# A change to a kernel

A Trainium2 kernel in raw Bass. Each change is traced through the code before it is run; then its result is given, and at the end why.

## The inputs

From the reference program:

~~~python
kernel_name = 'mk_decoder_postln_d1_seqx_r8_75a005'
~~~

The reference program's inputs, by name, type and shape:

~~~text
x: float32 [32, 64, 256]
ctx_2048: float32 [32, 64, 256]
L0_attn_Wq: float32 [256, 2048]
L0_attn_bq: float32 [2048]
L0_attn_Wc: float32 [256, 1]
L0_attn_bc: float32 [1]
L0_attn_Wk: float32 [256, 128]
L0_attn_bk: float32 [128]
L0_attn_Wv: float32 [256, 128]
L0_attn_bv: float32 [128]
L0_attn_Wlk: float32 [256, 2048]
L0_attn_blk: float32 [2048]
L0_attn_Wlv: float32 [256, 2048]
L0_attn_blv: float32 [2048]
L0_attn_qn_w: float32 [128]
L0_attn_kn_w: float32 [128]
L0_attn_sink_k: float32 [16, 128]
L0_attn_sink_v: float32 [16, 128]
L0_attn_Wo: float32 [2048, 256]
L0_attn_bo: float32 [256]
L0_xattn_Wh: float32 [2, 128, 128]
L0_xattn_wg_w: float32 [256, 256]
L0_xattn_wo_w: float32 [256, 256]
L0_xattn_gn_gamma: float32 [256]
L0_xattn_gn_beta: float32 [256]
L0_ffn_Wr: float32 [8, 256]
L0_ffn_Wg: float32 [8, 176, 256]
L0_ffn_Wu: float32 [8, 176, 256]
L0_ffn_Wd: float32 [8, 256, 176]
L0_ffn_Wsg: float32 [352, 256]
L0_ffn_Wsu: float32 [352, 256]
L0_ffn_Wsd: float32 [256, 352]
~~~

## The kernel

This version passes the check below. Parts that the changes do not touch are left out, as marked.

~~~python
from contextlib import ExitStack
import numpy as np
import concourse.bass as bass
from concourse import mybir
F32 = mybir.dt.float32
F32R = mybir.dt.float32r
BF16 = mybir.dt.bfloat16
U32 = mybir.dt.uint32
I32 = mybir.dt.int32
ALU = mybir.AluOpType
ACT = mybir.ActivationFunctionType
AX_X = mybir.AxisListType.X
P = 128
B, S, D = 32, 64, 256
TOK = B * S
TILES = TOK // P
KD = D // P
NH, HD = 16, 128
G = 4
ST = NH // G
STEPS = TILES * ST
GW = G * HD
BLK = 16
NC = S // BLK
NE_ = B * NC
# ... lines 26 to 31 left out
RH = D // HD
NE, EF, SF = 8, 176, 352
# ... lines 34 to 36 left out
CH = 4
CHUNKS = TILES // CH
CT = CH * P
PARTS = 3
# ... lines 41 to 47 stand in the diff
CW_BANKS = (4, 5, 6, 7, 0, 2, 1, 4)
EH = EF // 2
# ... lines 50 to 55 left out
XD = D + 2
# ... lines 57 to 64 left out
def wait(eng, sem, value):
    if not (isinstance(value, int) and value <= 0):
        eng.wait_ge(sem, value)
def carry(nc, stats):
    nc.vector.tensor_copy(stats[:, 101:102], stats[:, 0:1])
def program(nc, a, out, scratch):
    with ExitStack() as ctx:
        def sb(name, shape, dt=F32):
# ... lines 73 to 85 stand in the diff
            "rot_c": sb("rot_c", [P, 2, HD]),
            "rot_s": sb("rot_s", [P, 2, ROT]),
            "ckT": sb("ckT", [P, NE_]),
            "sink_rows": sb("sink_rows", [P, D]),
            "stats": sb("stats", [P, 128]),
            "w_parts": sb("w_parts", [P, CT], BF16),
            "wds_raw": sb("wds_raw", [P, 2, D]),
# ... lines 93 to 100 stand in the diff
        mem["routed_rows"] = routed_rows
        mem["cleared"] = ctx.enter_context(nc.semaphore("cleared"))
        mem["bo_loaded"] = ctx.enter_context(nc.semaphore("bo_loaded"))
        mem["sinks_placed"] = ctx.enter_context(nc.semaphore("sinks_placed"))
        mem["scattered"] = [ctx.enter_context(nc.semaphore(f"scattered{f}")) for f in range(CHUNKS)]
# ... lines 106 to 120 stand in the diff
def prologue(nc, a, scratch, mem, banks):
    w_split, wo, ident = mem["w_split"], mem["wo"], mem["ident"]
    arena = mem["arena"]
    prod = mem["qk_bias"][:, :, :].rearrange("p i n -> p (i n)")
    raw = [arena[:, 0:4096], arena[:, 4096:8192], arena[:, 0:4096]]
# ... lines 126 to 128 left out
    late = arena[:, KEPT0:ARENA]
# ... lines 130 to 146 left out
    bv_c = late[:, 2528:2529]
    bc_b = late[:, 2529:2530]
    logit = late[:, 2530:2546]
    weight = late[:, 2546:2562]
    one = [late[:, 2562 + i:2563 + i] for i in range(6)]
    mask = late[:, 2568:2568 + G * NK]
# ... lines 153 to 159 stand in the diff
            mem["used"].append(handle.num)
            return handle
# ... lines 162 to 181 left out
        def _(sp):
            sp.dma_start(x_blk, a["x"].rearrange("(e r) d -> e r d", r=BLK)).then_inc(loaded_blk, 16)
            sp.dma_start(x_t, a["xT"].rearrange("(k p) n -> p k n", p=P)[:, :, 0:P]).then_inc(x_loaded, 16)
            sp.dma_start(wo[:, :, :], a["Wo"].rearrange("(h p) n -> p h n", p=P)).then_inc(loaded_wo, 16)
# ... lines 186 to 193 left out
            for g in range(ST):
                for i, name in enumerate(("bq", "blk")):
                    sp.dma_start(mem["qk_bias"][:, i, g * GW:(g + 1) * GW],
                                 a[name][:, g * GW:(g + 1) * GW].partition_broadcast(P)).then_inc(mem["bias_loaded"][min(g, 1)], 16)
        @block.scalar
        def _(act):
            act.dma_start(wc_b, a["Wc"].partition_broadcast(P)).then_inc(loaded_blk, 16)
            act.dma_start(bc_b, a["bc"].partition_broadcast(P)).then_inc(loaded_blk, 16)
            for dst, src in ((sink_vT, a["sink_vT"]), (blvT, a["blvT"])):
                act.dma_start(dst, src).then_inc(loaded_sink, 16)
            act.dma_start(ident[:, :], a["ident"]).then_inc(ident_loaded, 16)
            act.dma_start(whT, a["WhT"].rearrange("h e d -> e h d")).then_inc(whT_loaded, 16)
            def high(i, k):
                src, hi, _ = halves_of(i, k)
                nc.scalar.activation(hi, src, ACT.Copy).then_inc(split_hi, 1)
# ... lines 209 to 216 stand in the diff
                             (wv6, a["Wv"].rearrange("(k p) n -> p k n", p=P)),
                             (bk_b, a["bk"].partition_broadcast(P)), (bv_c, a["bvT"])):
                act.dma_start(dst, src).then_inc(loaded_entry_w, 16)
            for dst, src in ((cos_e, a["cos_entry"]), (sin_e, a["sin_entry"]),
                             (cos_t, a["cos_token"]), (sin_t, a["sin_token"]),
                             (norm_w[:, 0, :], a["qn_w"].partition_broadcast(P)),
                             (norm_w[:, 1, :], a["kn_w"].partition_broadcast(P)), (mask, a["mask"])):
                act.dma_start(dst, src).then_inc(loaded_const, 16)
# ... lines 225 to 231 left out
            nc.scalar.activation(entryT, banks[0][:, 0:KD * P].rearrange("p (k e) -> p k e", k=KD),
                                 ACT.Copy).then_inc(entryT_copied, 1)
            act.wait_ge(cv_raw, 1)
            nc.scalar.activation(cvT, banks[2][:, 0:P], ACT.Identity, bias=bv_c).then_inc(cvT_done, 1)
            for i in (0, 2):
                act.wait_ge(cw_ready, i + 1)
                nc.scalar.activation(cw[:, 2 * i * D:2 * (i + 1) * D], banks[CW_BANKS[i]][:, :], ACT.Copy,
                                     scale=0.5).then_inc(cw_by_act, 1)
            act.wait_ge(loaded_raw[2], 16)
            high(2, 0)
            for i in (4, 6):
                act.wait_ge(cw_ready, i + 1)
                nc.scalar.activation(cw[:, 2 * i * D:2 * (i + 1) * D], banks[CW_BANKS[i]][:, :], ACT.Copy,
                                     scale=0.5).then_inc(cw_by_act, 1)
        @block.gpsimd
        def _(pool):
# ... lines 248 to 254 left out
            pool.dma_start(mem["sink_rows"][SINK0 + NH:SINK0 + SINKS, :], a["bo"]).then_inc(bo_loaded, 16)
# ... lines 256 to 258 left out
            nc.gpsimd.tensor_scalar(sink_l[:, SINK0:SINK0 + (lw + 1) * (NH - 1) + 1:lw + 1], sink_vT, 0.5, None,
                                    ALU.mult).then_inc(pool_own, 1)
            pool.wait_ge(pool_own, 5)
            nc.gpsimd.tensor_scalar(sink_l[:, lw - 1::lw], blvT, 0.5, None, ALU.mult).then_inc(sink_l_ready, 1)
            pool.wait_ge(x_loaded, 16)
            nc.gpsimd.tensor_copy(mem["x_parts"][:, 0], x_t).then_inc(pool_own, 1)
# ... lines 265 to 267 left out
            nc.gpsimd.tensor_scalar(one[1], one[0], 1.0 / HD, RMS_EPS, ALU.mult, ALU.add).then_inc(pool_own, 1)
# ... lines 269 to 271 left out
        def _(dve):
# ... lines 273 to 291 left out
            def low(i, k):
                src, hi, lo = halves_of(i, k)
# ... lines 294 to 301 left out
                nc.vector.scalar_tensor_tensor(out=mem["rot_c"][:, i, :], in0=cos_t, scalar=float(HD) ** 0.5,
                                               in1=norm_w[:, i, :], op0=ALU.mult, op1=ALU.mult)
# ... lines 304 to 338 left out
            nc.vector.tensor_tensor(rows, banks[3][SINK0:SINK0 + SINKS, 0:D], rows, ALU.add).then_inc(sink_rows_done, 1)
# ... lines 340 to 345 left out
        def _(pe):
# ... lines 347 to 373 left out
            for i in range(NH // 2):
# ... lines 375 to 378 left out
                nc.tensor.matmul(banks[CW_BANKS[i]][:, :], cvT, wo[:, 2 * i:2 * i + 2, :], start=True, stop=True).then_inc(cw_ready, 1)
            pe.wait_ge(sink_rows_done, 1)
            pe.wait_ge(ck_ready, 1)
            nc.tensor.transpose(banks[3][:, D:D + P], ck_rot, ident[:, :]).then_inc(ck_turned, 1)
# ... lines 383 to 390 left out
def store_cw(eng, scratch, mem, half):
# ... lines 392 to 394 left out
    for c in range(NC):
        eng.dma_start(to[c, :, cols, :], cw[c::NC, cols, :]).then_inc(mem["cw_stored"], 16)
def attention(nc, a, scratch, mem, banks):
    cursor = [0]
    def carve(n):
        cursor[0] += n
        return mem["arena"][:, cursor[0] - n:cursor[0]]
    wv_raw = mem["arena"][:, 0:KD * NH * HD].rearrange("p (k n) -> p k n", k=KD)
    v_sb = [carve(GW) for _ in range(ST)]
# ... lines 404 to 414 stand in the diff
    rot_part = carve(2 * G * ROT)
# ... lines 416 to 428 stand in the diff
    ss, inv = stats[:, 8:16], stats[:, 16:24]
    mx, sums, rsums = stats[:, 24:32], stats[:, 32:40], stats[:, 40:48]
# ... lines 431 to 433 left out
    bank_q, bank_k, bank_v, bank_t0, bank_t1, bank_s, bank_p, bank_o = banks
    with ExitStack() as ctx:
        def sem(name):
            handle = ctx.enter_context(nc.semaphore(name))
            mem["used"].append(handle.num)
            return handle
        q_proj, k_proj, v_proj = sem("q_proj"), sem("k_proj"), sem("v_proj")
        q_biased, k_biased, v_copied = sem("q_biased"), sem("k_biased"), sem("v_copied")
        summed_sq, ms_ready, inv_ready = sem("summed_sq"), sem("ms_ready"), sem("inv_ready")
        cos_part, sin_part, rotated, normed = sem("cos_part"), sem("sin_part"), sem("rotated"), sem("normed")
        q_turned, k_turned, qT_copied, kT_copied = sem("q_turned"), sem("k_turned"), sem("qT_copied"), sem("kT_copied")
        ck_placed, scored, maxed, s_shifted = sem("ck_placed"), sem("scored"), sem("maxed"), sem("s_shifted")
        exped, e_summed, e_recip, probs = sem("exped"), sem("e_summed"), sem("e_recip"), sem("probs")
        p_turned, pT_copied, ctx_ready, ctx_copied = sem("p_turned"), sem("pT_copied"), sem("ctx_ready"), sem("ctx_copied")
        x_loaded, res_loaded, cw_loaded = sem("x_loaded"), sem("res_loaded"), sem("cw_loaded")
        x_high, x_split = sem("x_high"), sem("x_split")
        pc_turned, pcT_copied, o_ready = sem("pc_turned"), sem("pcT_copied"), sem("o_ready")
# ... lines 451 to 456 stand in the diff
        def has(s0, g, lag):
            return not isinstance(s0, int) or 0 <= s0 + g - lag < STEPS
        def tiles(eng, tile):
            tile(0, 0)
            tile(1, ST)
            with eng.Fori(2, TILES) as t:
# ... lines 463 to 465 left out
        def _(sp):
# ... lines 467 to 469 left out
            def at(view, t):
                return view[t] if isinstance(t, int) else view[bass.ds(t, 1)][0]
            def tokens(t):
                wait(sp, x_split, t - 1)
                sp.dma_start(x_t, at(xT, t)).then_inc(x_loaded, 16)
            def rest(t):
                wait(sp, h_summed, t)
# ... lines 477 to 505 stand in the diff
                wait(pe, free, s)
                n = 0
                for k in range(KD):
                    for xs, part in ((x_hi, 0), (x_lo, 0), (x_hi, 1)):
                        last = nc.tensor.matmul(bank[:, :], xs[:, k, :], w_split[:, i, part, k, g * GW:(g + 1) * GW],
# ... lines 511 to 513 left out
            def tile(t, s0):
                for g in range(ST):
                    s = s0 + g
                    if isinstance(t, int) and t == 0 and g == 2:
# ... lines 518 to 540 stand in the diff
                            nc.tensor.matmul(bank_o[:, 0:D], pcT, cw_t, start=False, stop=False)
                            nc.tensor.matmul(bank_o[:, 0:D], sinkT[SINK0:SINK0 + SINKS, :],
                                             mem["sink_rows"][SINK0:SINK0 + SINKS, :], start=False,
                                             stop=True).then_inc(o_ready, 1)
                    if has(s0, g, 3):
# ... lines 546 to 552 left out
                        if g == 2:
                            nc.tensor.transpose(bank_p[0:PC + NH, 256:256 + P], p_comp, ident[:, :]).then_inc(pc_turned, 1)
                    if has(s0, g, 2):
                        wait(pe, s_shifted, s - 2)
                        wait(pe, kT_copied, s - 1)
                        wait(pe, qT_copied, s - 1)
# ... lines 559 to 570 left out
                    if has(s0, g, 3):
                        wait(pe, pT_copied, s - 2)
                        wait(pe, v_copied, s - 2)
                        wait(pe, qT_copied, min(s - 1, STEPS) if isinstance(s, int) else s - 1)
# ... lines 575 to 584 left out
            pe.wait_ge(kT_copied, STEPS)
            keep_running(nc, mem, bank_t1, 55)
        @block.scalar
        def _(act):
            def tile(t, s0):
# ... lines 590 to 602 stand in the diff
                            wait(act, pc_turned, t)
                        wait(act, ctx_ready, s - 3)
                        if isinstance(t, int) and t == 0 and g == 3:
                            act.wait_ge(zeroed, 5)
                        src = bank_p[:, 0:256].rearrange("p (a q) -> p a q", a=2)
# ... lines 608 to 612 left out
                        if g == 2:
                            wait(act, o_ready, t - 1)
                            for b in range(2):
                                nc.scalar.activation(pcT[b * PC:(b + 1) * PC, b * S:(b + 1) * S],
                                                     bank_p[0:PC, 256 + b * S:256 + (b + 1) * S], ACT.Copy)
                            nc.scalar.activation(sinkT[SINK0:SINK0 + NH, :], bank_p[PC:PC + NH, 256:256 + P],
                                                 ACT.Copy).then_inc(pcT_copied, 1)
                    if has(s0, g, 2):
                        wait(act, s_shifted, s - 1)
# ... lines 622 to 628 stand in the diff
                        for h in range(2 * G):
                            if h == G:
                                wait(act, k_biased, s + 1)
                            last = nc.scalar.activation(squares[:, h * HD:(h + 1) * HD], qk_b[:, h * HD:(h + 1) * HD], ACT.Square,
                                                        accum_out=ss[:, h:h + 1])
# ... lines 634 to 639 stand in the diff
        def _(dve):
            nc.vector.memset(pT, 0.0).then_inc(zeroed, 1)
            nc.vector.memset(pcT, 0.0).then_inc(zeroed, 1)
            nc.vector.memset(sinkT[SINK0:P, :], 1.0).then_inc(zeroed, 1)
            def wv_down(k, c0, c1):
                return nc.vector.tensor_tensor(w_split[:, 2, 1, k, c0:c1], wv_raw[:, k, c0:c1],
                                               w_split[:, 2, 0, k, c0:c1].bitcast(F32), ALU.subtract).then_inc(wv_split, 1)
            wv_down(0, 0, NH * HD)
            def split(t):
                wait(dve, x_loaded, t * 16)
                wait(dve, v_proj, t * ST)
                nc.vector.tensor_copy(x_hi, x_t).then_inc(x_high, 1)
                wait(dve, x_high, t)
                nc.vector.tensor_tensor(x_lo, x_t, x_hi.bitcast(F32), ALU.subtract).then_inc(x_split, 1)
            def tile(t, s0):
                for g in range(ST):
# ... lines 656 to 658 left out
                    if has(s0, g, 1):
                        r = rot[(g + 1) % 2]
                        wait(dve, cos_part, s)
                        wait(dve, sin_part, s)
                        rr = heads(r, 2 * G)[:, :, 0:ROT]
                        nc.vector.tensor_tensor(rr, rr, heads(rot_part, 2 * G), ALU.add).then_inc(rotated, 1)
# ... lines 665 to 670 stand in the diff
                        wait(dve, h_stats, t)
                        carry(nc, stats)
                        nc.vector.bn_aggr(mv, bn).then_inc(h_mv, 1)
                    if has(s0, g, 2):
# ... lines 675 to 681 left out
                        nc.vector.tensor_tensor(shifted[:, :, S:NK], sc[:, :, S:NK], over(mx[:, G:2 * G], NC + 1),
                                                ALU.subtract).then_inc(s_shifted, 1)
                    if has(s0, g, 0):
                        if isinstance(t, int) and t == 0 and g < 2:
                            dve.wait_ge(bias_loaded[g], 32 if g == 0 else 32 * (ST - 1))
                        wait(dve, summed_sq, s)
                        wait(dve, sin_part, s)
# ... lines 689 to 694 left out
                    if has(s0, g, 2):
# ... lines 696 to 703 left out
                        nc.vector.tensor_tensor(heads(p_loc, G), e_sb[:, :, 0:S], over(rsums[:, 0:G], S), ALU.mult)
                        if gg == 0:
                            wait(dve, pc_turned, t)
                        nc.vector.tensor_tensor(p_comp[:, gg * G * NC:(gg + 1) * G * NC].rearrange("p (h c) -> p h c", h=G),
# ... lines 708 to 713 stand in the diff
                                                ALU.add).then_inc(k_biased, 1)
                        wait(dve, k_turned, s - 1)
                        wait(dve, q_biased, s + 1)
                        wait(dve, k_biased, s + 1)
                        nc.vector.tensor_tensor(
                            rot[g % 2].rearrange("p (i h d) -> p i h d", i=2, h=G),
                            qk_b.rearrange("p (i h d) -> p i h d", i=2, h=G),
                            mem["rot_c"][:, :, :].unsqueeze(2).to_broadcast([P, 2, G, HD]), ALU.mult).then_inc(cos_part, 1)
# ... lines 722 to 730 stand in the diff
        @block.gpsimd
        def _(pool):
            pool.dma_start(ctx_sink := p_comp[:, 0:NH], a["sink_kT"]).then_inc(sinks_placed, 16)
            pool.wait_ge(sinks_placed, 16)
            for k in range(ST):
                for b in range(2):
                    nc.gpsimd.tensor_copy(kT[k][:, :, b, NK - 1:NK], ctx_sink[:, k * G:(k + 1) * G].unsqueeze(2)).then_inc(zeroed, 1)
            def tile(t, s0):
                for g in range(ST):
                    s = s0 + g
                    if has(s0, g, 1):
                        wait(pool, scored, s - ST)
# ... lines 743 to 745 left out
                        src = qk_b.rearrange("p (i h d) -> p i h d", i=2, h=G)
# ... lines 747 to 752 left out
                        last.then_inc(sin_part, 1)
                        wait(pool, inv_ready, s - 1)
                        wait(pool, summed_sq, s)
# ... lines 756 to 762 left out
                        nc.gpsimd.tensor_tensor(r, r, over(inv, HD), ALU.mult).then_inc(normed, 1)
                    if g == ST - 1 and has(s0, 0, ST):
                        rsqrt_var(t - 1)
                    if has(s0, g, 1):
                        gg = (g + ST - 1) % ST
                        tt = t if g else t - 1
                        src = (ckT_at(tt)).rearrange("p (b c) -> p b c", b=2)
# ... lines 770 to 772 left out
            def ckT_at(t):
                return mem["ckT"][:, t * 2 * NC:(t + 1) * 2 * NC] if isinstance(t, int) else mem["ckT"][:, bass.ds(t * (2 * NC), 2 * NC)]
            def rsqrt_var(t):
                wait(pool, h_mv, t + 1)
                nc.gpsimd.tensor_tensor(var_eps, mv[:, 1:2], ln_eps, ALU.add).then_inc(var_ready, 1)
                wait(pool, var_ready, t + 1)
# ... lines 779 to 785 stand in the diff
    mixT = low[:, 0:RH * P].rearrange("p (h q) -> p h q", h=RH)
    cursor = [RH * P]
    def carve(n):
        cursor[0] += n
        assert cursor[0] <= ARENA - 2 * TILES * D
# ... lines 791 to 797 stand in the diff
    assert cursor[0] <= FFN_KEPT0
    raw = raw_weights(mem)
    wd_raw = mem["wo"][0:EH, :, :]
    wds_raw = [mem["wds_raw"][:, 0, :], mem["wds_raw"][:, 1, :], mem["sink_rows"][:, :]]
    gu, wd, wds, _ = ffn_weights(mem)
    wo_w, gamma, beta, wr, before = ffn_small(mem)
# ... lines 804 to 806 left out
    with ExitStack() as ctx:
        def sem(name):
            return ctx.enter_context(nc.semaphore(name))
        cT_loaded = [sem(f"cT_loaded{i}") for i in range(2)]
        xg_ready, v_ready, xg_copied, v_stored = sem("xg_ready"), sem("v_ready"), sem("xg_copied"), sem("v_stored")
# ... lines 812 to 815 left out
        wd_hi_ready, wds_high, small_loaded = sem("wd_hi_ready"), sem("wds_high"), sem("small_loaded")
# ... lines 817 to 827 left out
        def _(sp):
            cTv = a["ctxT"].rearrange("(h p) n -> p h n", p=P)
            def load(t0, n):
                sp.dma_start(cT[t0 // RING % 2][:, :, t0 % RING * P:(t0 % RING + n) * P],
                             cTv[:, :, t0 * P:(t0 + n) * P]).then_inc(cT_loaded[t0 // RING % 2], 16)
# ... lines 833 to 841 left out
            sp.wait_ge(v_ready, RING)
            load(2 * RING, RING)
            for k in range(KD):
                sp.wait_ge(ffn_lo, 2 * (k + 1))
                load_raw(sp, a, mem, "upT", k)
            sp.wait_ge(v_ready, 2 * RING)
# ... lines 848 to 866 stand in the diff
                        pe.wait_ge(mem["ctx_loaded"], 16)
                    else:
                        pe.wait_ge(cT_loaded[t // RING % 2], 16 * (t // (2 * RING) + 1))
                    for h in range(RH):
                        last = nc.tensor.matmul(b_xg[i][:, D + h * P:D + (h + 1) * P], gram[:, h, :], buffer(t)[:, h, :],
# ... lines 872 to 877 stand in the diff
                    last.then_inc(v_ready, 1)
                if t > 0:
                    wait(pe, xg_copied, t)
                    for b in range(2):
                        for h in range(RH):
# ... lines 883 to 886 left out
            nc.tensor.matmul(b_s[0:S, 0:RH * S], zero[:, 0:S], zero[:, 0:RH * S], start=False, stop=True).then_inc(s_closed, 1)
            keep_running(nc, mem, psum[:, 4 * 512:5 * 512], 60)
        @block.scalar
        def _(act):
            for t in range(TILES):
                kind, q = quarter.get(t, (None, 0))
                if kind in ("gate", "up"):
# ... lines 894 to 899 stand in the diff
            act.wait_ge(mix_ready, 1)
            for h in range(RH):
                for b in range(2):
                    nc.scalar.activation(mixT[b * S:(b + 1) * S, h, b * S:(b + 1) * S], mix[0:S, h * S:(h + 1) * S], ACT.Copy)
        @block.vector
        def _(dve):
            nc.vector.memset(mixT, 0.0).then_inc(zeroed, 1)
            nc.vector.memset(zero, 0.0).then_inc(zeroed, 1)
            for t in range(TILES):
                wait(dve, v_ready, t + 1)
                nc.vector.tensor_copy(v_all[:, t, :], b_v[t % 2]).then_inc(v_stored, 1)
                kind, q = quarter.get(t, (None, 0))
                if kind == "down":
                    dve.wait_ge(wd_loaded, 32)
                    nc.vector.tensor_copy(quarter_of(kind, 0, q), quarter_of(kind, None, q)).then_inc(wd_hi_ready, 1)
                elif kind is not None:
                    dve.wait_ge(ffn_hi, q + 1 + 4 * (kind == "up"))
                    nc.vector.tensor_tensor(quarter_of(kind, 1, q), quarter_of(kind, None, q),
                                            quarter_of(kind, 0, q).bitcast(F32), ALU.subtract).then_inc(ffn_lo, 1)
            dve.wait_ge(s_closed, 1)
            dve.wait_ge(decay_loaded, 16)
            nc.vector.tensor_tensor(mix[0:S, :], b_s[0:S, 0:RH * S], decay[0:S, :], ALU.mult).then_inc(decayed, 1)
# ... lines 922 to 926 left out
            dve.wait_ge(v_stored, TILES)
# ... lines 928 to 947 left out
RING = 4
# ... lines 949 to 962 left out
def feed_forward(nc, a, mem, psum, out, routed_rows, y_rows, f32r):
    arena, x1, ident, stats = mem["arena"], mem["x1"], mem["ident"], mem["stats"]
    x1_row = mem["x1_row"]
# ... lines 966 to 970 left out
    cursor = [RH * P]
    def carve(n):
        cursor[0] += n
        assert cursor[0] <= FFN_KEPT0
        return low[:, cursor[0] - n:cursor[0]]
# ... lines 976 to 985 left out
    wo_w, gamma, beta, wr, before = ffn_small(mem)
# ... lines 987 to 999 left out
    wg = mem["wg"]
# ... lines 1001 to 1029 left out
    which, row = arena[:, m0 + 800:m0 + 800 + NBLK], arena[:, m0 + 840:m0 + 840 + NBLK]
# ... lines 1031 to 1052 left out
    with ExitStack() as ctx:
        def sem(name):
            return ctx.enter_context(nc.semaphore(name))
# ... lines 1056 to 1080 left out
        def has(b):
            return 0 <= b < NBLK
# ... lines 1083 to 1112 left out
        def _(pe):
# ... lines 1114 to 1155 left out
            def count(f):
# ... lines 1157 to 1165 left out
                src = seen if f else zero[:, 0:NE]
# ... lines 1167 to 1356 left out
        def _(act):
# ... lines 1358 to 1459 left out
            def h_high(b):
                act.wait_ge(h_turned, b + 1)
                wait(act, y_done, b - 1)
                nc.scalar.activation(hh[b % 2], b_h[b % 2], ACT.Copy).then_inc(hh_ready, 1)
            def keep(b):
                act.wait_ge(y_done, b + 1)
                if b >= YS:
                    act.wait_ge(y_sent[b % YS], 16 * (b // YS))
                nc.scalar.activation(ys[b % YS], b_y[b % 2], ACT.Identity, scale=xs[b % XS][:, D + 1:D + 2]).then_inc(ys_ready, 1)
# ... lines 1469 to 1485 left out
            for q in range(CHUNKS):
                act.wait_ge(t_bias, q + 1)
                norm(lambda t: x1[:, q * CH + t, :], lambda t: x1[:, q * CH + t, :], norm_o if q % 2 else norm_h,
                     CH if q < CHUNKS - 1 else CH // 2).then_inc(t_normed, 1)
        @block.vector
        def _(dve):
# ... lines 1492 to 1500 left out
            def moments(srcs, buffers, stats_sem, mv_sem, neg_sem, n):
# ... lines 1502 to 1511 left out
                nc.vector.tensor_scalar(neg.unsqueeze(2), mv[:, :, 0:1], -1.0, None, ALU.mult).then_inc(neg_sem, 1)
            def moments_o(f):
                dve.wait_ge(o_ready, f + 1)
                wait(dve, o_bias, f)
                o = b_f[f % 2].rearrange("p (h t e) -> p h t e", h=RH, t=CH)
                moments(lambda t: o[:, :, t, :], norm_o, o_stats, o_mv, o_neg, f + 1)
            def gate_n(f):
                dve.wait_ge(n_scaled, f + 1)
                dve.wait_ge(gate_stored, f + 1)
                nc.vector.tensor_tensor(turned[f % 2], turned[f % 2], gateT[:, f * CH * D:(f + 1) * CH * D], ALU.mult).then_inc(wy_ready, 1)
# ... lines 1522 to 1527 stand in the diff
                moments(lambda t: y[f % 2][:, t * D:(t + 1) * D], norm_h, h_stats, h_mv, h_neg, f + 1)
            def top(f):
# ... lines 1530 to 1532 left out
                nc.vector.tensor_tensor(score, lg, over(smax, NE), ALU.subtract).then_inc(less, 1)
# ... lines 1534 to 1809 left out
def constants():
# ... lines 1811 to 1829 left out
    before = (np.arange(NE)[None] < np.arange(NE)[:, None]).astype(np.float32).reshape(1, -1)
# ... lines 1831 to 1833 left out
def kernel(**inputs):
# ... lines 1835 to 1864 left out
    scratch = nc.dram_tensor("cw_scratch", (NE_ * NH, D), F32, kind="Internal").ap()
# ... lines 1866 to 1868 left out
~~~

## The check

Each version is built for the chip and then run in the instruction-level simulator with its race detector on. The run must end, and the outputs must be finite and agree with the reference within bounds. A version can fail by a data race, a semaphore race, a deadlock, NaN or inf, wrong values, a read of memory that it has not written, or a refusal by the build. The simulator fills memory that was never written with NaN and refuses most reads of bytes that still belong to an earlier tile.

## Change 1, to the kernel above

~~~diff
--- before.py
+++ after.py
@@ -41,7 +41,7 @@
 RMS_EPS = 1e-6
 LN_EPS = 1e-5
 GN_EPS = 1e-3
-KEPT0 = 9728
+KEPT0 = 9600
 ARENA = KEPT0 + 2848
 SCALE = float(HD) ** -0.5
 CW_AGAIN = NH // 2 - 1
@@ -73,13 +73,9 @@
             return ctx.enter_context(nc.sbuf_tensor(name, shape, dt))
         mem = {
             "w_split": sb("w_split", [P, 3, 2, KD, NH * HD], F32R),
-            "wo": sb("wo", [P, NH, D]),
-            "x1_row": sb("x1", [P, TILES, XD]),
             "arena": sb("arena", [P, ARENA]),
             "x_parts": sb("x_parts", [P, 2, KD, P], F32R),
             "gram": sb("gram", [P, RH, HD]),
-            "wh": sb("wh", [P, RH, HD]),
-            "wg": sb("wg", [P, KD, D]),
             "ident": sb("ident", [P, P]),
             "identb": sb("identb", [P, P], BF16),
             "maskb": sb("maskb", [P, G * NK], BF16),
@@ -93,8 +89,8 @@
         }
         routed_rows = nc.dram_tensor("routed_rows", (ROWS, XD), F32, kind="Internal").ap()
         y_rows = nc.dram_tensor("y_rows", (2 * TOK + ROWS, D), F32, kind="Internal").ap()
-        mem["x1"] = mem["x1_row"][:, :, 0:D]
-        mem["x1_flat"] = mem["x1_row"][:, :, :].rearrange("p t d -> p (t d)")[:, 0:TILES * D]
+        mem["x1_rows"] = nc.dram_tensor("x1_rows", (TILES, P, D), F32, kind="Internal").ap()
+        mem["x1_slots"] = mem["arena"][:, TILES * D:2 * TILES * D].rearrange("p (t d) -> p t d", t=TILES)
         psum = ctx.enter_context(nc.psum_tensor("psum", [P, 8 * 512], F32))
         banks = [psum[:, i * 512:(i + 1) * 512] for i in range(8)]
         mem["used"] = []
@@ -106,15 +102,27 @@
         mem["first_sent"] = [[ctx.enter_context(nc.semaphore(f"first_sent{i}{t}")) for t in range(CH)] for i in range(2)]
         mem["y_sent"] = [ctx.enter_context(nc.semaphore(f"y_sent{i}")) for i in range(YS)]
         mem["cw_stored"] = ctx.enter_context(nc.semaphore("cw_stored"))
-        mem["wg_loaded"] = ctx.enter_context(nc.semaphore("wg_loaded"))
+        mem["wh_loaded"] = ctx.enter_context(nc.semaphore("wh_loaded"))
+        mem["x1_stored"] = ctx.enter_context(nc.semaphore("x1_stored"))
+        mem["x1_back"] = [ctx.enter_context(nc.semaphore(f"x1_back{q}")) for q in range(CHUNKS)]
+        mem["x1_loaded"] = [ctx.enter_context(nc.semaphore(f"x1_loaded{q}")) for q in range(CHUNKS)]
         mem["wv_loaded"] = ctx.enter_context(nc.semaphore("wv_loaded"))
         mem["ctx_loaded"] = ctx.enter_context(nc.semaphore("ctx_loaded"))
         mem["raw_loaded"] = ctx.enter_context(nc.semaphore("raw_loaded"))
         mem["bias_loaded"] = [ctx.enter_context(nc.semaphore(f"bias_loaded{i}")) for i in range(2)]
         with nc.sbuf_tensor("qk_bias", [P, 2, NH * HD], F32) as qk_bias:
             mem["qk_bias"] = qk_bias
-            prologue(nc, a, scratch, mem, banks)
-            attention(nc, a, scratch, mem, banks)
+            with nc.sbuf_tensor("wo_raw", [P, NH, D], F32, side="right") as wo, \
+                    nc.sbuf_tensor("x_block", [P, TILES * D], F32, side="right") as x_block:
+                mem["wo"], mem["x1_flat"] = wo, x_block[:, :]
+                prologue(nc, a, scratch, mem, banks)
+            with nc.sbuf_tensor("wo_parts", [P, 2, NH, D], F32R, side="right") as wo_parts, \
+                    nc.sbuf_tensor("ctx_parts", [P, 2, GW], F32R, side="right") as ctx_parts:
+                mem["wo_parts"], mem["ctx_parts"] = wo_parts, ctx_parts
+                attention(nc, a, scratch, mem, banks)
+            for name, shape in (("wo", [P, NH, D]), ("x1_row", [P, TILES, XD]), ("wg", [P, KD, D])):
+                mem[name] = ctx.enter_context(nc.sbuf_tensor(name, shape, F32, side="right"))
+            mem["x1"] = mem["x1_row"][:, :, 0:D]
             mixing(nc, a, mem, psum)
         with nc.sbuf_tensor("ffn_parts", [P, 2 * NH * HD], F32R) as ffn_parts:
             feed_forward(nc, a, mem, psum, out, routed_rows, y_rows, ffn_parts)
@@ -153,7 +161,7 @@
     lw = SINK0 + SINKS
     sink_l = spare[:, 0:NH * lw]
     x_t = first_ctx(mem)
-    whT = mem["wg"][:, 0, :].rearrange("p (h d) -> p h d", h=RH)
+    whT = late[:, 0:256].rearrange("p (h d) -> p h d", h=RH)
     with ExitStack() as ctx:
         def sem(name):
             handle = ctx.enter_context(nc.semaphore(name))
@@ -209,8 +217,6 @@
             act.wait_ge(gram_ready, 1)
             nc.scalar.activation(mem["gram"][:, :, :], banks[2][:, 0:RH * HD].rearrange("p (h e) -> p h e", h=RH),
                                  ACT.Copy).then_inc(gram_copied, 1)
-            act.dma_start(mem["wh"][:, :, :], a["Wh"].rearrange("h d e -> d h e")).then_inc(mem["wg_loaded"], 16)
-            act.dma_start(mem["wg"][:, :, :], a["wg_w"].rearrange("(k p) n -> p k n", p=P)).then_inc(mem["wg_loaded"], 16)
             act.wait_ge(w_logits, 1)
             nc.scalar.activation(weight, logit, ACT.Exp).then_inc(w_exp, 1)
             for dst, src in ((wk6, a["Wk"].rearrange("(k p) n -> p k n", p=P)),
@@ -404,11 +410,12 @@
     shifted = heads(carve(G * NK), G)
     e_sb = heads(carve(G * NK), G)
     p_loc = carve(G * S)
-    ctxT = carve(GW)
     cw_t = carve(D)
     x_res = carve(D)
     h_sb = carve(D)
-    assert cursor[0] >= KD * NH * HD
+    x_t = carve(D).rearrange("p (k n) -> p k n", k=KD)
+    assert cursor[0] <= KD * NH * HD
+    cursor[0] = KD * NH * HD
     qk_b = carve(2 * GW)
     squares = carve(2 * GW)
     rot = [carve(2 * GW), carve(2 * GW)]
@@ -416,13 +423,15 @@
     qT = carve(GW)
     p_comp = carve(PC + NH)
     pcT = carve(P)
-    x_t = carve(D).rearrange("p (k n) -> p k n", k=KD)
     assert cursor[0] <= KEPT0
     cursor[0] = KEPT0
     pT = carve(GW).rearrange("p (h q) -> p h q", h=G)
     kT = [carve(G * 2 * NK).rearrange("p (h b k) -> p h b k", h=G, b=2) for _ in range(ST)]
     sinkT = carve(P)
-    w_split, wo, x1, ident = mem["w_split"], mem["wo"], mem["x1"], mem["ident"]
+    w_split, ident = mem["w_split"], mem["ident"]
+    wo, wo_hi, wo_lo = mem["wo"], mem["wo_parts"][:, 0], mem["wo_parts"][:, 1]
+    ctx_hi, ctx_lo = mem["ctx_parts"][:, 0], mem["ctx_parts"][:, 1]
+    slots = mem["x1_slots"]
     x_hi, x_lo = mem["x_parts"][:, 0], mem["x_parts"][:, 1]
     stats = mem["stats"]
     neg_half = stats[:, 0:8]
@@ -451,6 +460,7 @@
         h_summed, h_stats, h_mv, rstd_ready, x1_ready = sem("h_summed"), sem("h_stats"), sem("h_mv"), sem("rstd_ready"), sem("x1_ready")
         var_ready = sem("var_ready")
         zeroed, sinks_placed = sem("zeroed"), mem["sinks_placed"]
+        wo_high, wo_split, ctx_split, x1_stored = sem("wo_high"), sem("wo_split"), sem("ctx_split"), mem["x1_stored"]
         wv_high, wv_split = sem("wv_high"), sem("wv_split")
         bias_loaded = mem["bias_loaded"]
         block = ctx.enter_context(nc.Block())
@@ -477,29 +487,51 @@
                 sp.dma_start(x_res, at(xr, t)).then_inc(res_loaded, 16)
                 wait(sp, o_ready, t)
                 sp.dma_start(cw_t, at(cwr, t)).then_inc(cw_loaded, 16)
+            def keep(t):
+                wait(sp, x1_ready, t)
+                dst = mem["x1_rows"][t - 1] if isinstance(t, int) else mem["x1_rows"][bass.ds(t - 1, 1)][0]
+                src = slots[:, TILES - 1, :] if isinstance(t, int) and t == TILES else h_sb
+                sp.dma_start(dst, src).then_inc(x1_stored, 16)
+            def back(q, n=RING):
+                sp.wait_ge(x1_stored, 16 * (q * RING + n))
+                sp.dma_start(slots[:, q * RING:q * RING + n, :],
+                             mem["x1_rows"][q * RING:q * RING + n].rearrange("t p d -> p t d")).then_inc(mem["x1_back"][q], 16)
             rows_of = mem["routed_rows"].rearrange("(t p r) d -> t p r d", p=P, r=8)
             nothing = mem["wds_raw"][:, :, :].rearrange("p i d -> p (i d)")[:, 0:XD].unsqueeze(1).to_broadcast([P, 8, XD])
             def clear(t):
                 sp.dma_start(at(rows_of, t), nothing).then_inc(mem["cleared"], 16)
-            tokens(1)
             store_cw(sp, scratch, mem, 0)
             store_cw(sp, scratch, mem, 1)
             sp.wait_ge(mem["cw_stored"], 16 * 2 * NC)
             sp.wait_ge(wv_split, 3)
+            tokens(1)
             rest(0)
             clear(0)
             with sp.Fori(1, TILES - 1) as t:
                 tokens(t + 1)
                 rest(t)
+                keep(t)
                 clear(t)
             for t in range(TILES - 1, ROWS // (8 * P)):
                 clear(t)
             rest(TILES - 1)
+            keep(TILES - 1)
             sp.dma_start(first_ctx(mem), a["ctxT"].rearrange("(h p) n -> p h n", p=P)[:, :, 0:P]).then_inc(mem["ctx_loaded"], 16)
             sp.wait_ge(q_biased, STEPS)
             sp.wait_ge(k_biased, STEPS)
             for k in range(KD):
                 load_raw(sp, a, mem, "gateT", k)
+            sp.wait_ge(summed_sq, STEPS)
+            back(1)
+            sp.wait_ge(sin_part, STEPS)
+            sp.wait_ge(cos_part, STEPS)
+            back(0)
+            sp.dma_start(mem["rot_c"][:, :, :], a["Wh"].rearrange("h d e -> d h e")).then_inc(mem["wh_loaded"], 16)
+            sp.wait_ge(q_turned, STEPS - 1)
+            back(2)
+            sp.wait_ge(q_turned, STEPS)
+            back(3, RING - 1)
+            keep(TILES)
         @block.tensor
         def _(pe):
             def project(s, g, i, bank, free, done):
@@ -518,23 +550,26 @@
                         keep_running(nc, mem, bank_o, 45)
                     if has(s0, g, 2):
                         wait(pe, normed, s - 1)
-                        wait(pe, ctx_copied, s - 3)
                         wait(pe, kT_copied, s - 2)
                         src = rot[g % 2]
-                        for j in range(G):
-                            last = nc.tensor.transpose(bank_t0[:, j * P:(j + 1) * P], src[:, j * HD:(j + 1) * HD], ident[:, :])
-                        last.then_inc(q_turned, 1)
                         for j in range(G):
                             last = nc.tensor.transpose(bank_t1[:, j * P:(j + 1) * P],
                                                        src[:, GW + j * HD:GW + (j + 1) * HD], ident[:, :])
                         last.then_inc(k_turned, 1)
+                        wait(pe, ctx_split, s - 3)
+                        for j in range(G):
+                            last = nc.tensor.transpose(bank_t0[:, j * P:(j + 1) * P], src[:, j * HD:(j + 1) * HD], ident[:, :])
+                        last.then_inc(q_turned, 1)
                     if has(s0, g, 4):
-                        wait(pe, ctx_copied, s - 3)
+                        wait(pe, ctx_split, s - 3)
+                        if isinstance(t, int) and t == 1:
+                            pe.wait_ge(wo_split, g + 1)
                         if g == 0:
                             wait(pe, h_summed, t - 1)
                         for j in range(G):
-                            nc.tensor.matmul(bank_o[:, 0:D], ctxT[:, j * P:(j + 1) * P], wo[:, g * G + j, :],
-                                             start=g == 0 and j == 0, stop=False)
+                            for m, (c, w) in enumerate(((ctx_hi, wo_hi), (ctx_hi, wo_lo), (ctx_lo, wo_hi))):
+                                nc.tensor.matmul(bank_o[:, 0:D], c[:, j * P:(j + 1) * P], w[:, g * G + j, :],
+                                                 start=g == 0 and j == 0 and m == 0, stop=False)
                         if g == ST - 1:
                             wait(pe, pcT_copied, t)
                             wait(pe, cw_loaded, t * 16)
@@ -590,13 +625,13 @@
                 for g in range(ST):
                     s = s0 + g
                     if has(s0, g, 2):
-                        wait(act, q_turned, s - 1)
+                        wait(act, k_turned, s - 1)
                         wait(act, scored, s - 2)
-                        nc.scalar.activation(qT, bank_t0[:, :], ACT.Copy).then_inc(qT_copied, 1)
-                        wait(act, k_turned, s - 1)
                         nc.scalar.activation(kT[(g + 2) % ST][:, :, :, 0:S],
                                              bank_t1[:, :].rearrange("p (h b k) -> p h b k", h=G, b=2),
                                              ACT.Copy).then_inc(kT_copied, 1)
+                        wait(act, q_turned, s - 1)
+                        nc.scalar.activation(qT, bank_t0[:, :], ACT.Copy).then_inc(qT_copied, 1)
                     if has(s0, g, 3):
                         wait(act, p_turned, s - 2)
                         if g == 2:
@@ -622,7 +657,7 @@
                         nc.scalar.activation(e_sb, shifted, ACT.Exp, scale=SCALE).then_inc(exped, 1)
                     if has(s0, g, 3):
                         wait(act, ctx_ready, s - 2)
-                        nc.scalar.activation(ctxT, bank_t0[:, :], ACT.Copy, scale=0.5).then_inc(ctx_copied, 1)
+                        nc.scalar.activation(ctx_hi, bank_t0[:, :], ACT.Copy, scale=0.5).then_inc(ctx_copied, 1)
                     if has(s0, g, 0):
                         wait(act, q_biased, s + 1)
                         wait(act, ms_ready, s)
@@ -634,6 +669,10 @@
                         last.then_inc(summed_sq, 1)
                         wait(act, v_proj, s + 1)
                         nc.scalar.activation(v_sb[g], bank_v[:, :], ACT.Copy).then_inc(v_copied, 1)
+                        if isinstance(s, int) and 1 <= s <= ST:
+                            if s == 1:
+                                act.wait_ge(mem["cw_stored"], 16 * 2 * NC)
+                            nc.scalar.activation(wo_hi[:, (s - 1) * G:s * G, :], wo[:, (s - 1) * G:s * G, :], ACT.Copy).then_inc(wo_high, 1)
             nc.scalar.activation(w_split[:, 2, 0, 1, :], wv_raw[:, 1, :], ACT.Copy).then_inc(wv_high, 1)
             tiles(act, tile)
         @block.vector
@@ -665,6 +704,7 @@
                     if g == ST - 1 and has(s0, 0, ST):
                         wait(dve, o_ready, t)
                         wait(dve, res_loaded, t * 16)
+                        wait(dve, x1_stored, (t - 1) * 16)
                         nc.vector.tensor_tensor(h_sb, bank_o[:, 0:D], x_res, ALU.add).then_inc(h_summed, 1)
                         wait(dve, h_summed, t)
                         nc.vector.bn_stats(bn, h_sb).then_inc(h_stats, 1)
@@ -708,6 +748,10 @@
                                                 e_sb[:, :, S:S + NC], over(rsums[:, G:2 * G], NC), ALU.mult)
                         nc.vector.tensor_tensor(p_comp[:, PC + gg * G:PC + (gg + 1) * G].unsqueeze(2), e_sb[:, :, NK - 1:NK],
                                                 rsums[:, G:2 * G].unsqueeze(2), ALU.mult).then_inc(probs, 1)
+                    if has(s0, g, 3):
+                        wait(dve, ctx_copied, s - 2)
+                        nc.vector.scalar_tensor_tensor(out=ctx_lo, in0=bank_t0[:, :], scalar=0.5, in1=ctx_hi.bitcast(F32),
+                                                       op0=ALU.mult, op1=ALU.subtract).then_inc(ctx_split, 1)
                     if has(s0, g, 0):
                         wait(dve, k_proj, s + 1)
                         nc.vector.tensor_tensor(qk_b[:, GW:2 * GW], bank_k[:, :], mem["qk_bias"][:, 1, g * GW:(g + 1) * GW],
@@ -722,9 +766,17 @@
                         if isinstance(t, int) and t == 0 and g == 0:
                             wv_down(1, GW, NH * HD)
                             dve.wait_ge(wv_split, 3)
+                        if isinstance(s, int) and ST - 1 <= s < 2 * ST - 1:
+                            i = s - ST + 1
+                            dve.wait_ge(wo_high, i + 1)
+                            nc.vector.tensor_tensor(wo_lo[:, i * G:(i + 1) * G, :], wo[:, i * G:(i + 1) * G, :],
+                                                    wo_hi[:, i * G:(i + 1) * G, :].bitcast(F32), ALU.subtract).then_inc(wo_split, 1)
                     if g == ST - 1 and has(s0, 0, ST):
                         wait(dve, rstd_ready, t)
-                        dst = x1[:, t - 1, :] if isinstance(t, int) else x1[:, bass.ds(t - 1, 1), :].squeeze(1)
+                        dst = h_sb
+                        if isinstance(t, int) and t == TILES:
+                            dve.wait_ge(q_turned, STEPS)
+                            dst = slots[:, TILES - 1, :]
                         nc.vector.tensor_scalar(dst, h_sb, mv[:, 0:1], rstd, ALU.subtract, ALU.mult).then_inc(x1_ready, 1)
             tiles(dve, tile)
             wait(dve, x1_ready, TILES)
@@ -779,7 +831,7 @@
                 nc.gpsimd.tensor_tensor(rstd, var_eps, neg_half[:, 0:1], ALU.pow).then_inc(rstd_ready, 1)
             tiles(pool, tile)
 def mixing(nc, a, mem, psum):
-    arena, x1, ident = mem["arena"], mem["x1"], mem["ident"]
+    arena, x1, ident = mem["arena"], mem["x1_slots"], mem["ident"]
     v_all = arena[:, 0:TILES * D].rearrange("p (t d) -> p t d", t=TILES)
     x1T = arena[:, TILES * D:2 * TILES * D].rearrange("p (t d) -> p t d", t=TILES)
     low = arena[:, 2 * TILES * D:ARENA]
@@ -791,7 +843,7 @@
         return low[:, cursor[0] - n:cursor[0]]
     gT = [carve(D) for _ in range(2)]
     cT = [carve(RING * D).rearrange("p (h n) -> p h n", h=RH) for _ in range(2)]
-    gram, wh = mem["gram"], mem["wh"]
+    gram, wh = mem["gram"], mem["rot_c"]
     decay = carve(RH * S)
     mix = carve(RH * S)
     zero = carve(P).bitcast(BF16)
@@ -848,19 +900,26 @@
             load(3 * RING, RING)
             sp.dma_start(decay[0:S, :], a["decay"]).then_inc(decay_loaded, 16)
             for dst, src in ((wo_w, a["wo_w"].rearrange("(k p) n -> p k n", p=P)), *[(gb[:, k:k + 1], a[name][:, k * P:(k + 1) * P].rearrange("o p -> p o"))
-                               for gb, name in ((gamma, "gn_gamma"), (beta, "gn_beta")) for k in range(KD)], (wr, a["WrT"].rearrange("(k p) e -> p k e", p=P)),
-                             (before, a["before"].partition_broadcast(P))):
+                               for gb, name in ((gamma, "gn_gamma"), (beta, "gn_beta")) for k in range(KD)], (wr, a["WrT"].rearrange("(k p) e -> p k e", p=P))):
                 sp.dma_start(dst, src).then_inc(small_loaded, 16)
-            sp.wait_ge(small_loaded, 16 * 7)
+            sp.dma_start(mem["wg"][:, :, :], a["wg_w"].rearrange("(k p) n -> p k n", p=P)).then_inc(small_loaded, 16)
+            sp.wait_ge(mem["x1_stored"], 16 * TILES)
+            for q in range(CHUNKS):
+                sp.dma_start(mem["x1"][:, q * CH:(q + 1) * CH, :],
+                             mem["x1_rows"][q * CH:(q + 1) * CH].rearrange("t p d -> p t d")).then_inc(mem["x1_loaded"][q], 16)
+            sp.wait_ge(v_ready, TILES)
+            sp.dma_start(before, a["before"].partition_broadcast(P)).then_inc(small_loaded, 16)
+            sp.wait_ge(small_loaded, 16 * 8)
         @block.tensor
         def _(pe):
-            pe.wait_ge(mem["wg_loaded"], 32)
             pe.wait_ge(zeroed, 2)
             nc.tensor.matmul(b_s[0:S, 0:RH * S], zero[:, 0:S], zero[:, 0:RH * S], start=True, stop=False)
             for t in range(TILES + 1):
                 i = t % 2
                 if t < TILES:
                     wait(pe, xg_copied, t - 1)
+                    if t % RING == 0:
+                        pe.wait_ge(mem["x1_back"][t // RING], 16)
                     for k in range(KD):
                         nc.tensor.transpose(b_xg[i][:, k * P:(k + 1) * P], x1[:, t, k * P:(k + 1) * P], ident[:, :])
                     if t == 0:
@@ -872,6 +931,8 @@
                                                 start=True, stop=True)
                     last.then_inc(xg_ready, 1)
                     wait(pe, v_stored, t - 1)
+                    if t == 0:
+                        pe.wait_ge(mem["wh_loaded"], 16)
                     for h in range(RH):
                         last = nc.tensor.matmul(b_v[i][:, h * HD:(h + 1) * HD], buffer(t)[:, h, :], wh[:, h, :],
                                                 start=True, stop=True)
@@ -894,6 +955,8 @@
                     act.wait_ge(raw_loaded, 16 * KD * (1 if kind == "gate" else 2))
                     nc.scalar.activation(quarter_of(kind, 0, q), quarter_of(kind, None, q), ACT.Copy).then_inc(ffn_hi, 1)
                 wait(act, xg_ready, t + 1)
+                if t == TILES - 1:
+                    act.wait_ge(mem["x1_stored"], 16 * TILES)
                 nc.scalar.activation(x1T[:, t, :], b_xg[t % 2][:, 0:D], ACT.Copy)
                 wait(act, s_added, t - 1)
                 nc.scalar.activation(gT[t % 2], b_xg[t % 2][:, D:2 * D], ACT.Copy).then_inc(xg_copied, 1)
@@ -1522,6 +1585,7 @@
             def moments_h(f):
                 dve.wait_ge(mixed, f + 1)
                 dve.wait_ge(n_turned, f + 1)
+                dve.wait_ge(mem["x1_loaded"][f], 16)
                 nc.vector.tensor_tensor(tok(y[f % 2]), tok(b_f[f % 2]), four(x1, f), ALU.add).then_inc(h_ready, 1)
                 dve.wait_ge(h_ready, f + 1)
                 wait(dve, h_bias, f)
~~~

### Trace

1. Hunks in order, without judgement.
- KEPT0 goes 9728→9600, so ARENA = 12448 words.
- `wo`, `x1`, `wh` and `wg` leave the fixed list. DRAM `x1_rows` and `x1_slots` = arena 4096:8192 are added.
- In `program` the new semaphores are wh_loaded, x1_stored, x1_back[4] and x1_loaded[4].
- Right-side scopes: `wo_raw` and `x_block` for the prologue; `wo_parts` and `ctx_parts` for attention; then `wo`, `x1_row` and `wg`.
- Prologue: `whT` moves to late[0:256], and the wh and wg loads are removed.
- Attention carve: ctxT is gone and x_t is below 4096. `wo`, hi/lo parts and slots are named.
- SP: `keep`, `back`, a later `tokens(1)`, and Wh into rot_c.
- PE: k is transposed before q, ctx_split waits are added, and wo uses three products.
- ACT: kT is copied before qT; ctx_hi and wo_hi are written.
- DVE: x1_stored wait, ctx_lo, wo_lo, and the x1 destination h_sb or slot 15.
- Mixing: x1 = slots, wh = rot_c, plus wg, x1_row and `before` loads and waits.
- Feed-forward: x1_loaded wait.

2. Space in bytes. w_split 98304, arena 49792, x_parts 2048, gram 1024, ident 512, identb 256, maskb 552 (NK=69), rot_c 1024, rot_s 512 (ROT=64), ckT 512, sink_rows 1024, stats 512, w_parts 1024, wds_raw 2048, qk_bias 16384. The sum is 175528. Attention adds 32768+4096, giving 212392 against about 212,800. The margin is about 400 bytes, thin but positive. The mixing phase has 175528+16384+16512+2048 = 210472.

3. Carves. 2048+276+276+256+4·256 = 3880 ≤ 4096. Then 4096+1024+1024+2048+512+512+80+128 = 9424 ≤ 9600. The kept part is 512+2208+128 = 2848, which ends exactly at ARENA. ROT=64 agrees with the old assertion (9720 ≤ 9728).

4. Does attention read a dead `wo`? The old handle covers the top 16384 bytes of the right side if that stack grows downward. `wo_parts` takes the top 32768, so part 1 (wo_lo) lies exactly on wo_raw and part 0 (wo_hi) on x_block. The subtraction is then in place, element for element. ACT writes wo_hi from s=1 after `act.wait_ge(mem["cw_stored"], 16 * 2 * NC)` = 128, so the stores out of x_block have landed. DVE at s=3..6 waits `wo_high` i+1, so ACT has read each slice before it changes. PE at s=4+g waits `wo_split` g+1. All three counts match. The stack placement rests on the allocator, whose code is not printed.

5. x_t now overlaps wv_raw. `tokens(1)` follows `sp.wait_ge(wv_split, 3)`, and DVE makes the third increment at s=0 without needing tile 1's x. The overlap is ordered and no cycle forms.

6. k before q: does `wait(dve, k_turned, s - 1)` still guard rot[g%2]? At step s PE reads that buffer for step s-2, and q's transposes now follow the k_turned increment. Alone, this wait no longer covers them. DVE earlier in the step must have score s-2 for `shifted`; PE issues that score after `wait(pe, qT_copied, s - 1)`, hence after q's transposes. From s=3, DVE also waits `ctx_copied` s-2, which follows ctx_ready on PE, again behind those transposes. At s=2 the score orders it too; its wait line is left out, but `shifted` reads the score result.

7. bank_t0. PE at s waits `ctx_split` s-3 before q. ACT's qT copy from the previous step was awaited by PE before its score. The ctx matmul waits qT_copied; ACT reads, then DVE waits ctx_copied s-2 and reads. At s=66 the min gives 64 and ctx_split 63 was awaited. ACT and DVE never read the bank unordered.

8. ctx_hi is overwritten at step s after ctx_ready s-2, which PE issues after step s's wo matmuls; ctx_lo follows ctx_copied. Could DVE's new wait hang? For s it needs PE step s, which needs biases counted s and probs s-2, both produced earlier on DVE. The projection's x_split comes from a split whose position is left out; it must already precede DVE's q bias on the same step. No cycle appears.

9. Operand rules: ctx_lo takes one PSUM input and one SBUF input, and writes SBUF F32R. The matmul pairs are F32R with F32R, and `start` is true only for the first product, so one accumulation group remains.

10. h_sb storage. For t=1 the x1_stored wait is 0; for t=2 it is 16; for t=16 it is 240. keep(t) waits x1_ready t, so only one of these DMAs is in flight and the shared counter cannot be filled by a later one. SP issues keep(1..14) in the loop, then 15, then 16. In loop trip t, x1_ready t needs rest(t-1) and tokens(t+1) at most, both already issued.

11. back. Slots 4-7 are squares, after summed_sq 64. Slots 0-3 are qk_b, after sin_part and cos_part 64. Slots 8-11 are rot[0], after q_turned 63 (step 62). Slots 12-14 are rot[1], after 64. Storage waits are 128, 64, 192 and 240. Slot 15 is written by DVE after q_turned 64 and stored by keep(16). Because q_turned now comes last on PE, it covers k's reads too. Semaphore-at-full-count means landed data, as the Trainium skill's DMA page says.

12. Wh enters rot_c after cos_part 64; PE waits wh_loaded 16 before its first use.

13. Mixing. x1T[t] lies on slot t. ACT writes after xg_ready t+1, and PE had waited x1_back[t//4]. At t=15 ACT also waits x1_stored 256, so keep(16) has finished reading. x1_row loads wait 256, and `moments_h` waits x1_loaded[f]. The small count is 1+4+1+1+1 = 8. wg was awaited by PE before; now SP waits 128 for it before the block ends. `before` follows v_ready 16, after wh's and cT's last reads; its address is left out.

14. `whT` at late[0:256]: part of the prologue's other views of `late` is left out. The printed removal point is `act.wait_ge(gram_ready, 1)` ahead of the later weight loads, which fits reuse, but cannot be settled fully.

15. Forecast: every printed hand-over closes. The riskiest access is DVE's rot write after only k_turned, closed by the score chain through `wait(pe, qT_copied, s - 1)`. The remaining doubt is the thin SBUF margin, the right-side aliasing and whT's hidden neighbours. A pass is expected.

Verdict before the run: it passes the check (chance of passing: 73 in 100).

### Result

The version passed the check.

## Why change 1 passed

A near version failed with a data race:

~~~text
RaceCondition: Single-core race (core 0)
WRITE(arena) without proper synchronization with prior op READ(arena) which is PE instruction #3495, but this WRITE is only synchronized with PE instructions through #3494. The current op is SDMA packets on HWDGE queue of SP (qSPDynamicHW) engines 0,1,2,3,4,5,6,7,8,9,10,11,12,13,14,15 (#107 on engine 0).
Prior Instruction I-1243 :  PE Matmult wait:S[ctx_split]>=61 out=[dt.float32@psum_set+1536:[[4096, 128], [1, 128]]] in=[dt.float32@ident_set:[[128, 128], [1, 128]], dt.float32@arena_set+6144:[[12448, 128], [1, 128]]] start_tensor_calc=True stop_tensor_calc=True is_transpose=True tile_size=(128, 128) tile_position=(0, 0) 
[cut]
~~~

From that version to this one:

~~~diff
--- before.py
+++ after.py
@@ -103,5 +103,4 @@
         mem["y_sent"] = [ctx.enter_context(nc.semaphore(f"y_sent{i}")) for i in range(YS)]
         mem["cw_stored"] = ctx.enter_context(nc.semaphore("cw_stored"))
-        mem["wg_loaded"] = ctx.enter_context(nc.semaphore("wg_loaded"))
         mem["wh_loaded"] = ctx.enter_context(nc.semaphore("wh_loaded"))
         mem["x1_stored"] = ctx.enter_context(nc.semaphore("x1_stored"))
@@ -529,7 +528,7 @@
             back(0)
             sp.dma_start(mem["rot_c"][:, :, :], a["Wh"].rearrange("h d e -> d h e")).then_inc(mem["wh_loaded"], 16)
-            sp.wait_ge(k_turned, STEPS - 1)
+            sp.wait_ge(q_turned, STEPS - 1)
             back(2)
-            sp.wait_ge(k_turned, STEPS)
+            sp.wait_ge(q_turned, STEPS)
             back(3, RING - 1)
             keep(TILES)
@@ -777,5 +776,5 @@
                         dst = h_sb
                         if isinstance(t, int) and t == TILES:
-                            dve.wait_ge(k_turned, STEPS)
+                            dve.wait_ge(q_turned, STEPS)
                             dst = slots[:, TILES - 1, :]
                         nc.vector.tensor_scalar(dst, h_sb, mv[:, 0:1], rstd, ALU.subtract, ALU.mult).then_inc(x1_ready, 1)
~~~

The easiest place to break is the reuse of `rot` as `x1_slots`. `rot[0]` spans arena words 6144 to 7168, the same words as slots 8 to 11, which `back(2)` fills by DMA. This change makes PE transpose the k half first and the q half second, so `k_turned` is raised while q reads of the same buffer are still to come.

The line that keeps it right is `sp.wait_ge(q_turned, STEPS - 1)` before `back(2)`. PE raises `q_turned` to 63 at s = 64, after the q transposes from `rot[0]`. `sp.wait_ge(q_turned, STEPS)` does the same for `rot[1]`, words 7168 to 8192, before `back(3, RING - 1)`.

The near version waited on `k_turned` in both places, and also in DVE's wait before it writes slot 15, which lies in `rot[1]`. Its message names PE #3495, a transpose that waits `ctx_split>=61` and reads arena at 6144. That is s = 64 with s-3 = 61, the first q head of `rot[0]`. The SP write was ordered only through #3494, likely the last k transpose, and is likely `back(2)`. The rule comes from the message and the code: a write must be ordered after the last read of its bytes, here by a wait for a PE increment on or after that read.

On a chip. No chip run of this version is shown, and a pass in the simulator leaves that open.

The trace in hindsight. Step 11 decided it: it placed slots 8-11 on `rot[0]`, slots 12-14 on `rot[1]`, and noted that `q_turned` "now comes last on PE". The near run fails on exactly that hand-over. Step 15 ranked the in-loop rewrite of `rot` as riskier; the near message does not concern that access.

The recount gives 212392 of about 212,800 bytes, carves of 3880, 9424 and 2848 words, storage waits of 128, 64, 192 and 240, and eight small loads.

The pass settles for this checker the fit in space, the in-place split that step 4 rested on a guessed right-side placement, and the `whT` neighbours that step 14 could not see. Step 6 (the score wait), step 8 (the position of `split`) and step 13 (the address of `before`) also leaned on left-out lines.

To carry over. When a change reorders two groups of reads of one buffer, each with its own semaphore, check that every later writer covering both halves is ordered, directly or through a chain of waits, behind the group now issued last (by its semaphore, a later matmul's increment on the same engine, or an explicit drain there), and match the writer's word range to each half.
